# A change to a kernel

A Trainium2 kernel in raw Bass. Each change is traced through the code before it is run; then its result is given, and at the end why.

## The inputs

From the reference program:

~~~python
kernel_name = 'mk_flamingo_gated_d1_seqx_r4_7b7fe6'
~~~

The reference program's inputs, by name, type and shape:

~~~text
x: float32 [2, 1024, 256]
ctx_768: float32 [2, 154, 192]
g_xattn: float32 [1]
g_ffn: float32 [1]
L0_xattn_Wq: float32 [256, 1024]
L0_xattn_Wk: float32 [192, 1024]
L0_xattn_Wv: float32 [192, 1024]
L0_xattn_Wo: float32 [1024, 256]
L0_xattn_bo: float32 [256]
L0_ffn_ln_gamma: float32 [256]
L0_ffn_ln_beta: float32 [256]
L0_ffn_router_w: float32 [8, 256]
L0_ffn_gate_up_w: float32 [8, 1024, 256]
L0_ffn_down_w: float32 [8, 256, 512]
~~~

## The kernel

This version passes the check below. Parts that the changes do not touch are left out, as marked.

~~~python
from contextlib import ExitStack
import concourse.bass as bass
from concourse import mybir
ALU = mybir.AluOpType
ACT = mybir.ActivationFunctionType
F32 = mybir.dt.float32
F32R = mybir.dt.float32r
BF16 = mybir.dt.bfloat16
I32 = mybir.dt.int32
U32 = mybir.dt.uint32
U16 = mybir.dt.uint16
AX_X = mybir.AxisListType.X
P = 128
# ... lines 14 to 16 left out
def at_least(eng, sem, value):
    if not isinstance(value, int) or value > 0:
        eng.wait_ge(sem, value)
# ... lines 20 to 27 left out
def gated_xattn_moe(nc, x, ctxT, g_x, g_f, Wq, Wk, Wv, Wo, bo, gamma, beta, rwT, guT, dnT, out):
    B, SEQ, D = x.shape
    CD, NKB = ctxT.shape[1], ctxT.shape[2]
# ... lines 31 to 33 left out
    E = rwT.shape[1]
    FF2 = guT.shape[2]
    FF = FF2 // 2
    N = B * SEQ
    NT = N // P
    CK = CD // 2
    KD = D // P
    KF = FF // P
    HQ = 4
    UPT = H // HQ
    TPI, GPI = 4, 2
    UPI = UPT * TPI
    NI = NT // TPI
# ... lines 47 to 49 left out
    NBLK = -(-PW // P)
    LASTB = PW - (NBLK - 1) * P
# ... lines 52 to 54 left out
    REG = N + P
    MT = (2 * N - E) // P + E
    DUMMY = E * REG
    RW = D + 1
    RT = 2 * N // P // E
    LOOPS = MT // RT
# ... lines 61 to 76 stand in the diff
        def sem(name):
            return ctx.enter_context(nc.semaphore(name))
        bank = [ctx.enter_context(nc.psum_tensor(f"bank{n}", [P, 512], F32)) for n in range(8)]
        S_BANK, TA, TB, O_BANK, M_BANK = bank[0:2], bank[2], bank[3], bank[4:6], bank[6:8]
        V_BANK = [bank[4], bank[5], bank[2], bank[3]]
# ... lines 82 to 92 stand in the diff
            s[name] = [sem(f"s_{name}{k}") for k in range(n)]
        ident = sb("ident", [P, P])
        gx = sb("gx", [P, 1]); gf = sb("gf", [P, 1])
        tgx = sb("tgx", [P, 1]); tgf = sb("tgf", [P, 1])
        table = sb("table", [P, 2, MT], U16)
        order = sb("order", [P, E], U16)
        with ExitStack() as fctx:
            def fsb(name, shape, dt=F32):
                return fctx.enter_context(nc.sbuf_tensor(name, shape, dt))
            with ExitStack() as early:
                gu_raw = early.enter_context(nc.sbuf_tensor("gu_raw", [P, E, KD * FF2], F32))
            gu_lo = fsb("gu_lo", [P, E, KD * FF2], F32R)
            gu_hi = fsb("gu_hi", [P, E, KD * FF2], F32R)
            with ExitStack() as early:
                dn_raw = early.enter_context(nc.sbuf_tensor("dn_raw", [P, E, KF * D], F32))
            dn_lo = fsb("dn_lo", [P, E, KF * D], F32R)
            dn_hi = fsb("dn_hi", [P, E, KF * D], F32R)
            xq = [fsb(f"xq{n}", [P, RW]) for n in range(2)]
            tok = [fsb(f"tok{n}", [P, 1], U32) for n in range(2 * RT)]
# ... lines 112 to 121 stand in the diff
        def load_part(sp, rank, e, n):
            src, raw, first, count = ((guT, gu_raw, 0, 1), (guT, gu_raw, 1, 1), (dnT, dn_raw, 0, KF))[n]
# ... lines 124 to 126 left out
            sp.dma_start(raw[:, E - 1 - rank, first * CHUNK:(first + 1) * CHUNK].rearrange("p (c f) -> p c f", f=width), w).then_inc(s["w_in"][n], 16)
        def load_rows(sp, i, p, free=True):
            j = RT * i + p
            r = sp.value_load(table[0:1, 1, bass.ds(j, 1)] if not isinstance(j, int) else table[0:1, 1, j:j + 1], min_val=0, max_val=DUMMY // P)
            if free:
                sp.wait_ge(s["eT_ps"], j - 1)
                sp.wait_ge(s["e_tok"], j - 1)
            sp.dma_start(xq[p % 2][:, :], queue[bass.ds(r * P, P), :]).then_inc(s["xq_in"][p % 2], 16)
        CHUNKS = [(gu_raw, gu_hi, gu_lo, 0), (gu_raw, gu_hi, gu_lo, CHUNK), (dn_raw, dn_hi, dn_lo, 0)]
        def split_high(act, rank, n):
            act.wait_ge(s["w_in"][n], 16 * (rank + 1))
            raw, hi, _, col = CHUNKS[n]
            at = (slice(0, P), E - 1 - rank, slice(col, col + CHUNK))
            nc.scalar.copy(hi[at], raw[at]).then_inc(s["w_hi"], 1)
        def split_low(dve, rank, n):
            dve.wait_ge(s["w_hi"], 3 * rank + n + 1)
# ... lines 143 to 148 stand in the diff
            q_hi, q_lo = [None, None], [None, None]
            x1 = asb("x1", [P, NT, D])
            wo_hi = asb("wo_hi", [P, INNER // P, D], F32R)
# ... lines 152 to 166 left out
            gate = asb("gate", [P, 2, TPI]); pick1 = asb("pick1", [P, 2, TPI, E]); top = asb("top", [P, TPI, E]); topm = asb("topm", [P, TPI])
            chosen = asb("chosen", [P, TPI, E], BF16)
# ... lines 169 to 175 left out
            rank_j = asb("rank_j", [P, MT]); row_j = asb("row_j", [P, MT]); none_left = asb("none_left", [P, MT])
# ... lines 177 to 180 left out
            before = asb("before", [P, P], BF16)
# ... lines 182 to 199 left out
            rows = asb("rows", [P, 2, TPI, RW])
# ... lines 201 to 227 left out
            WARMING = 34
            JOB_SLOT = {0: 0, 1: 1, 2: 2, 4: 3, 5: 4}
# ... lines 230 to 235 stand in the diff
                return (r // 2) * (SEQ // P) + 2 * (i + k) + r % 2
            def two_tiles(i, b):
                first = b * (SEQ // P) + 2 * (i - 1)
# ... lines 239 to 241 left out
            def _(sp):
# ... lines 243 to 259 left out
                def send_output(i):
                    sp.wait_ge(s["out0"], 2 * (i + 1))
                    for b in range(B):
                        dst = out[bass.ds((b * (SEQ // P) + 2 * i) * P, 2 * P), :].rearrange("(t p) d -> p t d", p=P)
                        sp.dma_start(dst, out0[:, 2 * b:2 * b + 2, :]).then_inc(s["out0_q"], 16)
# ... lines 265 to 272 left out
                for p in range(2):
                    r = sp.value_load(lead_row[0:1, p:p + 1], min_val=0, max_val=DUMMY // P)
                    sp.dma_start(xq[p][:, :], queue[bass.ds(r * P, P), :]).then_inc(s["xq_in"][p], 16)
# ... lines 276 to 280 left out
                sp.wait_ge(s["scores"][1], UPI * NI)
                load_parts([(1, n) for n in range(3)])
                sp.wait_ge(s["table_a"], 1)
# ... lines 284 to 304 stand in the diff
                        load_rows(sp, i + (p + 2) // RT, (p + 2) % RT)
                for j in range(RT * LOOPS + 2, MT):
                    load_rows(sp, *divmod(j, RT))
            @block.gpsimd
            def _(pool):
# ... lines 310 to 351 left out
                for c in range(4):
                    part = slice(2 * c, 2 * c + 2)
# ... lines 354 to 356 left out
                def route_rstd(i, k, b):
                    two = slice(2 * b, 2 * b + 2)
                    pool.wait_ge(s[("stat1", "stat2")[k]][b], i)
                    nc.gpsimd.tensor_tensor(vare_b[:, k, two], mv_b[:, k, two, 1], eps[:, 0:2], ALU.add).then_inc(s["var"][2 * k + b], 1)
                    pool.wait_ge(s["var"][2 * k + b], i)
                    nc.gpsimd.tensor_tensor(rstd_b[:, k, two], vare_b[:, k, two], neg_half[:, 0:2], ALU.pow).then_inc(s["rstd"][2 * k + b], 1)
                def first_norm(i, b):
                    route_rstd(i, 0, b)
                    nc.gpsimd.drain()
                    two, shape = slice(2 * b, 2 * b + 2), [P, 2, D]
                    nc.gpsimd.tensor_tensor(xin[:, two, :], two_tiles(i, b), mv_b[:, 0, two, 0:1].to_broadcast(shape), ALU.subtract)
                    nc.gpsimd.drain()
                    nc.gpsimd.tensor_tensor(xin[:, two, :], xin[:, two, :], rstd_b[:, 0, two].unsqueeze(2).to_broadcast(shape), ALU.mult).then_inc(s["xin"][b], 1)
# ... lines 370 to 378 left out
                    nc.gpsimd.tensor_tensor(xf[:, two, :], xf[:, two, :], beta_b[:, :].unsqueeze(1).to_broadcast(shape), ALU.add).then_inc(s["xf"], 1)
# ... lines 380 to 435 left out
                def tokens(i, p):
                    j = RT * i + p
                    static = isinstance(j, int) and j < UNROLLED
                    pool.wait_ge(s["xq_in"][p % 2], 16 * ((RT // 2) * i + p // 2 + 1))
                    at_least(pool, s["e_idx"], j - 2 * RT + 1 if static else j - RT + 1)
                    nc.gpsimd.tensor_tensor(tok[j % (2 * RT) if static else p][:, :], xq[p % 2][:, D:RW].bitcast(U32), no_offset[:, :],
                                            ALU.add).then_inc(s["e_tok"], 1)
                def scatter_add(i, p):
                    j = RT * i + p
                    static = isinstance(j, int) and j < UNROLLED
                    pool.wait_ge(s["e_ysb"], j + 1)
                    pool.wait_ge(s["e_tok"], j + 1)
# ... lines 448 to 454 stand in the diff
                nc.gpsimd.drain()
                tokens(0, 0)
                tokens(0, 1)
                pool.wait_ge(s["rows_q"], 16 * 2 * TPI * (NI - 2))
                number_tokens(NI - 1)
                nc.gpsimd.drain()
                route_rstd(NI, 0, 0)
# ... lines 462 to 495 stand in the diff
                with pool.Fori(UNROLLED // RT, LOOPS) as i:
# ... lines 497 to 500 left out
                pool.wait_ge(s["e_add"], 16 * MT)
            @block.tensor
            def _(pe):
# ... lines 504 to 517 left out
                def group_job(g, par, k, banks, free):
                    at = M_BANK[banks[k]]
# ... lines 520 to 528 left out
                    else:
                        if k == 1:
                            pe.wait_ge(s["proj_sb"][0], g + 1)
                        for m in range(2):
                            pair = 2 * (k - 1) + m
                            cols = slice(pair * P, (pair + 1) * P)
# ... lines 535 to 568 left out
                def attend(i, u, waits=False):
# ... lines 570 to 576 left out
                    at = O_BANK[(u % UPT) // 2]
                    col0 = (u % 2) * HQ * DH
                    g = u % UPT
                    for b in range(NBLK):
                        rows = P if b < NBLK - 1 else LASTB
# ... lines 582 to 606 left out
                def turn_features(i, b):
                    pe.wait_ge(s["xf"], 2 * i - 1 + b)
                    for a in range(2 * KD):
                        last = nc.tensor.transpose((TA, TB)[b][:, a * P:(a + 1) * P],
                                                   xf[:, 2 * b + a // KD, (a % KD) * P:(a % KD + 1) * P], ident[:, :])
                    last.then_inc(s["xfT_ps"], 1)
                def router_logits(i, b, at):
# ... lines 614 to 618 left out
                    last.then_inc(s["logits"], 1)
                def rows_before(i):
                    pe.wait_ge(s["chosen"], i)
# ... lines 622 to 627 left out
                    for j in range(TPI):
                        last = nc.tensor.matmul(TB[:, LG0 + TPI * E:LG0 + (TPI + 1) * E], ones[:, :], chosen[:, j, :],
# ... lines 630 to 636 stand in the diff
                        for b in range(B):
                            turn_features(i, b)
# ... lines 639 to 645 stand in the diff
                    last = isinstance(i, int) and i == NI - 1
                    ahead = scores(i, u + 2) if not (last and u + 2 >= UPI) else iter(())
# ... lines 648 to 650 left out
                    if not first and u == TURN + 1:
                        for m in range(2):
# ... lines 653 to 659 stand in the diff
                        transpose_out(i, u)
                    next(ahead, None)
                    if not (first and u == 0):
# ... lines 663 to 682 left out
                def values(b, ms):
                    for m in ms:
                        n = b * (len(pieces) // 2) + m
                        at = V_BANK[n % 4]
# ... lines 687 to 690 left out
                        for a in range(2):
                            blk, j = pieces[2 * m + a]
                            lo = P + blk * P - j * NKB
# ... lines 694 to 745 left out
                def transpose_hidden(i, p):
                    j = RT * i + p
# ... lines 748 to 754 stand in the diff
                    pe.wait_ge(s["e_hT_lo"], j + 1)
                    at_least(pe, s["e_ysb"], j - 1)
# ... lines 757 to 762 left out
                    last.then_inc(s["e_y"], 1)
# ... lines 764 to 771 stand in the diff
                        pe.wait_ge(s["table"], 1)
# ... lines 773 to 785 stand in the diff
                    if more:
                        transpose_rows(i + (p + 1) // RT, (p + 1) % RT)
# ... lines 788 to 793 stand in the diff
                for u in range(UPI):
# ... lines 795 to 800 left out
                pe.wait_ge(s["w_lo"], 2)
                pe.wait_ge(s["exp"][0], UPI * NI)
# ... lines 803 to 820 left out
            def _(act):
# ... lines 822 to 828 left out
                def high_part(g, k, banks, par):
                    act.wait_ge(s["proj"][k], g + 1)
                    at = M_BANK[banks[k]]
# ... lines 832 to 848 left out
                def transposed_out(i, u):
                    half = (u % UPT) // 2
                    act.wait_ge(s["ot_ps"][half], TPI * i + u // UPT)
                    nc.scalar.copy(oT_hi[:, 4 * half:4 * half + 4, :].rearrange("p c t -> p (c t)"), O_BANK[half][:, :]).then_inc(s["ot_hi"][half], 1)
# ... lines 853 to 855 left out
                def router_exp(i):
                    act.wait_ge(s["lsh"], i)
                    nc.scalar.activation(ex[:, :, :], lsh[:, :, :], ACT.Exp).then_inc(s["ex"], 1)
                def slot(i, u):
                    first = isinstance(i, int) and i == 0
# ... lines 861 to 892 left out
                def rows_T(i, p):
                    j = RT * i + p
                    act.wait_ge(s["eT_ps"], j + 1)
                    at_least(act, s["e_up"], j)
                    nc.scalar.copy(xqT_hi[:, :, :].rearrange("p c t -> p (c t)"), XT_BANK[:, 0:KD * P]).then_inc(s["eT_hi"], 1)
# ... lines 898 to 905 stand in the diff
                    at_least(act, s["e_y"], j)
                    nc.scalar.copy(hidT_hi[:, :, :].rearrange("p c t -> p (c t)"), HT_BANK[:, :]).then_inc(s["e_hT_hi"], 1)
# ... lines 908 to 921 stand in the diff
                    nc.scalar.copy(xfT[:, 4:8, :].rearrange("p c t -> p (c t)"), TB[:, :]).then_inc(s["xfT_sb"][1], 1)
                def expert_slot(i, p, more=True):
                    j = RT * i + p
                    static = isinstance(j, int)
                    tile_before = (i - 1, RT - 1) if p == 0 else (i, p - 1)
                    hidden_T(*tile_before)
                    silu(i, p)
                    if static and j == 2:
                        turned_features(NI)
                    if static and j == 3:
# ... lines 932 to 958 stand in the diff
                    for p in range(RT):
                        expert_slot(i, p)
                for j in range(RT * LOOPS, MT):
# ... lines 962 to 965 left out
            def _(dve):
                v = nc.vector
                def then(ins):
                    v.drain()
                    return ins
# ... lines 971 to 988 left out
                def low_part(g, k, banks, par):
                    dve.wait_ge(s["proj_hi"][k], g + 1)
                    at = M_BANK[banks[k]]
# ... lines 992 to 1017 left out
                def transposed_out(i, u):
                    half = (u % UPT) // 2
                    part = slice(4 * half, 4 * half + 4)
                    dve.wait_ge(s["ot_hi"][half], TPI * i + u // UPT)
                    nc.vector.tensor_tensor(oT_lo[:, part, :].rearrange("p c t -> p (c t)"), O_BANK[half][:, :],
                                            oT_hi[:, part, :].rearrange("p c t -> p (c t)").bitcast(F32), ALU.subtract).then_inc(s["ot_sb"][half], 1)
# ... lines 1024 to 1037 left out
                def norm_stats(i, b):
# ... lines 1039 to 1041 left out
                    v.drain()
# ... lines 1043 to 1045 left out
                def first_norm(b):
                    dve.wait_ge(s["rstd"][b], NI)
                    for j in (2 * b, 2 * b + 1):
                        last = v.tensor_scalar(xin[:, j, :], pick(x1, tile_at(NI, j - TPI)), mv_b[:, 0, j, 0:1], rstd_b[:, 0, j:j + 1], ALU.subtract, ALU.mult)
                    last.then_inc(s["xin"][b], 1)
# ... lines 1051 to 1057 stand in the diff
                    for j in (2 * b, 2 * b + 1):
                        last = v.scalar_tensor_tensor(xf[:, j, :], xf[:, j, :], rstd_b[:, 1, j:j + 1], beta_b[:, :], ALU.mult, ALU.add)
                    last.then_inc(s["xf"], 1)
                def start_output(i, b):
                    two = slice(2 * b, 2 * b + 2)
                    at_least(dve, s["out0_q"], 32 * (i - 1))
                    v.scalar_tensor_tensor(out0[:, two, :], xin[:, two, :], tgf[:, 0:1], two_tiles(i, b), ALU.mult, ALU.add).then_inc(s["out0"], 1)
                def turned_features(i):
                    dve.wait_ge(s["xfT_ps"], 2 * i)
                    v.tensor_copy(xfT[:, 4:8, :].rearrange("p c t -> p (c t)"), TB[:, :]).then_inc(s["xfT_sb"][1], 1)
                def clamped_logits(i, at):
                    dve.wait_ge(s["logits"], 2 * i)
                    v.tensor_scalar(lg[:, :, :], at[:, LG0:LG0 + TPI * E].rearrange("p (t e) -> p t e", t=TPI),
                                    CLAMP, -CLAMP, ALU.min, ALU.max).then_inc(s["lg_read"], 1)
                def shifted_logits(i):
                    v.drain()
                    then(v.tensor_reduce(lmax[:, :], lg[:, :, :], AX_X, ALU.max))
                    v.tensor_tensor(lsh[:, :, :], lg[:, :, :], over_experts(lmax[:, :]), ALU.subtract).then_inc(s["lsh"], 1)
                def router_probs(i):
                    dve.wait_ge(s["ex"], i)
                    then(v.tensor_reduce(esum[:, :], ex[:, :, :], AX_X, ALU.add))
                    then(v.tensor_scalar(esum[:, :], esum[:, :], ROUTER_EPS, None, ALU.add))
                    then(v.reciprocal(erec[:, :], esum[:, :]))
# ... lines 1081 to 1087 stand in the diff
                    then(v.tensor_tensor(pick1[:, k, :, :], top[:, :, :], over_experts(topm[:, :]), ALU.is_equal))
                    if k == 0:
                        then(v.scalar_tensor_tensor(pr[1][:, :, :], pick1[:, 0, :, :], -4.0, pr[0][:, :, :], ALU.mult, ALU.add))
                    else:
                        v.tensor_tensor(chosen[:, :, :], pick1[:, 0, :, :], pick1[:, 1, :, :], ALU.add).then_inc(s["chosen"], 1)
                def count_rows(i):
                    dve.wait_ge(s["pos_ps"], i)
                    v.tensor_tensor(pos[:, :, :], TB[:, LG0:LG0 + TPI * E].rearrange("p (t e) -> p t e", t=TPI),
                                    base_cnt[:, :].unsqueeze(1).to_broadcast([P, TPI, E]), ALU.add)
                    v.drain()
                    v.tensor_tensor(base_cnt[:, :], base_cnt[:, :], TB[:, LG0 + TPI * E:LG0 + (TPI + 1) * E], ALU.add).then_inc(s["pos_read"], 1)
                def number_rows(i):
                    then(v.tensor_tensor(pos[:, :, :], pos[:, :, :], region0[:, :, :], ALU.add))
                    then(v.tensor_tensor(posm[:, :, :, :], pick1[:, :, :, :], pos[:, :, :].unsqueeze(1).to_broadcast([P, 2, TPI, E]), ALU.mult))
                    then(v.tensor_reduce(rowf[:, :, :], posm[:, :, :, :], AX_X, ALU.add))
                    v.tensor_copy(row[:, :, :], rowf[:, :, :]).then_inc(s["row_sb"], 1)
# ... lines 1104 to 1108 left out
                def route_step(i, u):
                    if u in (5, 6):
# ... lines 1111 to 1116 stand in the diff
                        choose(i, 1)
                    if u == COUNT + 1:
                        number_rows(i)
                def slot(i, u):
                    first = isinstance(i, int) and i == 0
# ... lines 1122 to 1124 left out
                        route_step_early(i, u)
                    ahead = maxima(i, u + 2) if not (last and u + 2 >= UPI) else iter(())
# ... lines 1127 to 1133 stand in the diff
                    dve.wait_ge(s["ptB"], UPI * i + u + 1)
                    nc.vector.tensor_copy(pT[u % 2][:, 3:5, :].rearrange("p b t -> p (b t)"), TB[:, 0:2 * P]).then_inc(s["ptB_sb"], 1)
# ... lines 1136 to 1142 left out
                    if w == 7 and not last:
# ... lines 1144 to 1153 stand in the diff
                        add_residual(i, u)
                for m in range(H // 2):
# ... lines 1156 to 1208 left out
                def rank_experts():
# ... lines 1210 to 1220 left out
                    then(v.tensor_scalar(out_tiles[:, :], cnti[:, :], least, None, ALU.max))
                def tiles_ahead(tiles_e, out_start):
# ... lines 1223 to 1228 stand in the diff
                    v.tensor_tensor(past[:, cols, :], slots, end[:, :].unsqueeze(1).to_broadcast(by_slot), ALU.is_ge)
                    then(v.tensor_tensor(within[:, cols, :], slots, start[:, :].unsqueeze(1).to_broadcast(by_slot), ALU.is_ge))
# ... lines 1231 to 1249 stand in the diff
                    then(v.tensor_tensor(end[:, :], start_a[:, :], full[:, :], ALU.add))
                    then(fill_slots(0, NA)).then_inc(s["table_a"], 1)
                    then(v.tensor_scalar(used[:, :], start_a[:, :], -1.0, float(NA), ALU.mult, ALU.add))
                    then(v.scalar_tensor_tensor(used[:, :], used[:, :], 0.0, full[:, :], ALU.max, ALU.min))
                def count_tiles():
# ... lines 1255 to 1260 left out
                def rows_T(i, p):
                    j = RT * i + p
                    dve.wait_ge(s["eT_hi"], j + 1)
                    nc.vector.tensor_tensor(xqT_lo[:, :, :].rearrange("p c t -> p (c t)"), XT_BANK[:, 0:KD * P],
                                            xqT_hi[:, :, :].rearrange("p c t -> p (c t)").bitcast(F32), ALU.subtract).then_inc(s["eT_lo"], 1)
                def gated(i, p):
# ... lines 1267 to 1273 stand in the diff
                    nc.vector.tensor_tensor(hidT_lo[:, :, :].rearrange("p c t -> p (c t)"), HT_BANK[:, :],
                                            hidT_hi[:, :, :].rearrange("p c t -> p (c t)").bitcast(F32), ALU.subtract).then_inc(s["e_hT_lo"], 1)
                def expert_slot(i, p, more=True):
# ... lines 1277 to 1338 stand in the diff
                    for p in range(RT):
# ... lines 1340 to 1345 left out
def kernel(**inputs):
# ... lines 1347 to 1355 left out
    B, SEQ, D = laid['x'].shape
# ... lines 1357 to 1366 left out
~~~

## The check

Each version is built for the chip and then run in the instruction-level simulator with its race detector on. The run must end, and the outputs must be finite and agree with the reference within bounds. A version can fail by a data race, a semaphore race, a deadlock, NaN or inf, wrong values, a read of memory that it has not written, or a refusal by the build. The simulator fills memory that was never written with NaN and refuses most reads of bytes that still belong to an earlier tile. The race detector takes semaphore waits and drains, with what follows from them, as order. Queue order serves between TensorE's matmuls and transposes, except in the row-tile case below; on another engine it does not order a compute instruction's write after an earlier compute instruction's read, whatever the distance. It also counts as data races, when nothing orders them, two engines on one PSUM bank and 32-partition quadrant, reads included; two matmuls from different row tiles of one tiling mode into one bank and quadrant; and two Pool instructions in which different Q7 cores both read or both write the same 16 partitions, the cores being counted from each operand's start partition. A wait on an engine's compute instruction covers its earlier compute instructions. Most reads of SBUF or PSUM bytes last written under another tensor's name are refused, padding included.

## Change 1, to the kernel above

~~~diff
--- before.py
+++ after.py
@@ -61,16 +61,15 @@
     CHUNK = KF * D
     GAPS = (96, 96, 136, 304)
     NA = 11
-    SENDS = 6
-    COUNT_SLOT = 7
+    COUNT_SLOT = 6
     UNROLLED = 24
-    NEEDED = {0: 0, 2: 1, 5: 2, 7: 3, 9: 4, 15: 5, 18: 6, 21: 7}
-    SPLITS = {0: ((1, 0), (1, 1)), 1: ((1, 2),), 2: ((2, 0),), 3: ((2, 1),), 4: ((2, 2),), 5: ((3, 0), (3, 1)), 6: ((3, 2),),
-              7: ((4, 0), (4, 1)), 8: ((4, 2),), 12: ((5, 0),), 13: ((5, 1),), 14: ((5, 2),), 15: ((6, 0),), 16: ((6, 1),), 17: ((6, 2),),
-              18: ((7, 0),), 19: ((7, 1),), 20: ((7, 2),)}
-    LOADS = {0: ((2, 0), (2, 1)), 1: ((2, 2),), 2: ((3, 0),), 3: ((3, 1),), 4: ((3, 2), (4, 0)), 5: ((4, 1),), 6: ((4, 2),),
-             9: ((5, 0),), 10: ((5, 1),), 11: ((5, 2),), 12: ((6, 0),), 13: ((6, 1),), 14: ((6, 2),),
-             15: ((7, 0),), 16: ((7, 1),), 17: ((7, 2),)}
+    FIRST_USE = {2: 1, 5: 2, 7: 3, 9: 4, 15: 5, 18: 6, 21: 7}
+    LOADS = {0: ((2, 0), (2, 1)), 1: ((2, 2), (3, 0)), 2: ((3, 1),), 3: ((3, 2),), 4: ((4, 0),), 5: ((4, 1),), 6: ((4, 2),),
+             9: ((5, 0), (5, 1)), 10: ((5, 2),), 12: ((6, 0), (6, 1)), 13: ((6, 2),), 15: ((7, 0), (7, 1)), 16: ((7, 2),)}
+    HIGHS = {1: ((1, 2), (2, 0)), 2: ((2, 1), (2, 2)), 3: ((3, 0),), 4: ((3, 1),), 5: ((3, 2),), 6: ((4, 0),), 7: ((4, 1),), 8: ((4, 2),),
+             11: ((5, 0),), 12: ((5, 1),), 13: ((5, 2),), 14: ((6, 0),), 15: ((6, 1),), 16: ((6, 2),), 17: ((7, 0),), 18: ((7, 1),), 19: ((7, 2),)}
+    LOWS = {1: ((1, 2),), 2: ((2, 0),), 3: ((2, 1), (2, 2), (3, 0)), 5: ((3, 1),), 6: ((3, 2), (4, 0)), 7: ((4, 1),), 9: ((4, 2),),
+            11: ((5, 0),), 12: ((5, 1),), 13: ((5, 2),), 14: ((6, 0),), 15: ((6, 1),), 16: ((6, 2),), 17: ((7, 0),), 18: ((7, 1),), 19: ((7, 2),)}
     with ExitStack() as ctx:
         def sb(name, shape, dt=F32):
             return ctx.enter_context(nc.sbuf_tensor(name, shape, dt))
@@ -82,11 +81,11 @@
         queue = nc.dram_tensor("expert_queue", [E * REG + P, RW], F32)
         s = {}
         for name in ("ones const ctx_in wv_in wq_in wo_in small_in tanh wq_hi wq_lo kp k_hi k_lo vp vdone "
-                     "out0 out0_q xf xfT_ps logits lg_read lsh ex chosen pos_ps pos_read row_sb rows_q gated pads_q "
+                     "out0 out0_q xf xfT_ps logits lg_read lsh ex chosen pos_ps pos_read row_sb rows_q gated pads_q picked "
                      "k_zero zero pads lead order table_a table rows_made zero_q wo_split "
                      "ptA ptB ptA_sb ptB_sb pv y y_sb "
                      "xstat xrstd xn xres "
-                     "w_hi w_lo eT_ps eT_hi eT_lo e_gate e_silu e_up e_hid e_hT_ps e_hT_hi e_hT_lo e_y e_ysb e_tok e_idx e_add").split():
+                     "w_hi w_lo w_lo_pool eT_ps eT_hi eT_lo e_gate e_silu e_up e_hid e_hT_ps e_hT_hi e_hT_lo e_y e_ysb e_tok e_idx e_add").split():
             s[name] = sem("s_" + name)
         for name, n in dict(x_in=4, wk_in=2, scores=2, smax=2, exp=2, o_sb=2, ot_ps=2, ot_hi=2, ot_sb=2, proj=5, proj_hi=5, proj_sb=5,
                             stat1=2, stat2=2, var=4, rstd=4, xin=2, xfT_sb=2, xq_in=2, w_in=3).items():
@@ -112,10 +111,10 @@
             to_row = fsb("to_row", [P, 1], U32); no_offset = fsb("no_offset", [P, 1], U32)
             xqT_hi = fsb("xqT_hi", [P, KD, P], F32R)
             xqT_lo = fsb("xqT_lo", [P, KD, P], F32R)
-            hid = [fsb(f"hid{n}", [P, FF]) for n in range(2)]
+            hid = fsb("hid", [P, FF])
             hidT_hi = fsb("hidT_hi", [P, KF, P], F32R)
             hidT_lo = fsb("hidT_lo", [P, KF, P], F32R)
-            yq = [fsb(f"yq{n}", [P, D]) for n in range(2)]
+            yq = [fsb(f"yq{n}", [P, D]) for n in range(RT)]
         G_BANK, U_BANK, XT_BANK, HT_BANK, Y_BANK = bank[0], bank[1], bank[6], bank[4], (bank[5], bank[7])
         def expert_at(sp, rank):
             return sp.value_load(order[0:1, rank:rank + 1] if isinstance(rank, int) else order[0:1, bass.ds(rank, 1)], min_val=0, max_val=E - 1)
@@ -143,6 +142,13 @@
             raw, hi, lo, col = CHUNKS[n]
             at = (slice(0, P), E - 1 - rank, slice(col, col + CHUNK))
             nc.vector.tensor_tensor(lo[at], raw[at], hi[at].bitcast(F32), ALU.subtract).then_inc(s["w_lo"], 1)
+        def split_low_pool(pool, rank, n):
+            pool.wait_ge(s["w_hi"], 3 * rank + n + 1)
+            raw, hi, lo, col = CHUNKS[n]
+            at = (slice(0, P), E - 1 - rank, slice(col, col + CHUNK))
+            nc.gpsimd.tensor_tensor(lo[at], raw[at], hi[at].bitcast(F32), ALU.subtract).then_inc(s["w_lo_pool"], 1)
+        def low_parts(rank, n):
+            return 3 * rank + n - (2 if rank > 0 else 0)
         with ExitStack() as actx:
             def asb(name, shape, dt=F32):
                 return actx.enter_context(nc.sbuf_tensor(name, shape, dt))
@@ -230,6 +236,8 @@
             JOB_BANK = [0, 1, 0, 0, 1]
             FIRST_BANK = [0, 1, 0, 1, 0]
             TURN, LOGIT, COUNT = 9, 10, 14
+            def count_unit(i):
+                return COUNT - 1 if isinstance(i, int) and i == NI - 1 else COUNT
             LG0 = 2 * P
             def tile_at(i, n):
                 k, r = divmod(n, TPI)
@@ -284,21 +292,24 @@
                 sp.wait_ge(s["rows_q"], 16 * 2 * (NT - TPI))
                 for j in range(UNROLLED):
                     if j + 2 == NA:
-                        send_output(NI - 1)
+                        sp.wait_ge(s["table"], 1)
+                        sp.wait_ge(s["rows_q"], 16 * 2 * NT)
+                        sp.wait_ge(s["pads_q"], 16 * E)
+                        sp.wait_ge(s["zero_q"], 32)
+                    load_rows(sp, *divmod(j + 2, RT))
+                    if j == 0:
+                        sp.wait_ge(s["pv"], UPI * NI)
+                    if j == 3:
+                        sp.wait_ge(s["y"], NT)
+                    if j == COUNT_SLOT + 1:
                         sp.wait_ge(s["pads"], 1)
                         for e in range(E):
                             first = sp.value_load(pad[0:1, e:e + 1], min_val=0, max_val=DUMMY - P)
                             sp.dma_start(queue[bass.ds(first, P), :], zrow[:, :]).then_inc(s["pads_q"], 16)
-                        sp.wait_ge(s["table"], 1)
-                        sp.wait_ge(s["rows_q"], 16 * 2 * NT)
-                        sp.wait_ge(s["pads_q"], 16 * E)
+                    if j == NA - 1:
+                        send_output(NI - 1)
+                    if j == NA + 1:
                         sp.wait_ge(s["out0_q"], 32 * NI)
-                        sp.wait_ge(s["zero_q"], 32)
-                    load_rows(sp, *divmod(j + 2, RT))
-                    if j == 2:
-                        sp.wait_ge(s["pv"], UPI * NI)
-                    if j == 4:
-                        sp.wait_ge(s["y"], NT)
                     load_parts(LOADS.get(j, ()))
                 with sp.Fori(UNROLLED // RT, LOOPS) as i:
                     for p in range(RT):
@@ -448,7 +459,7 @@
                     at_least(pool, s["e_add"], 16 * j)
                     nc.gpsimd.tensor_tensor(to_row[:, :], tok[j % (2 * RT) if static else p][:, :], no_offset[:, :], ALU.add).then_inc(s["e_idx"], 1)
                     nc.gpsimd.drain()
-                    nc.gpsimd.indirect_dma_start(out[:, :], bass.IndirectOffsetOnAxis(to_row[:, 0:1], 0), yq[p % 2][:, :], None,
+                    nc.gpsimd.indirect_dma_start(out[:, :], bass.IndirectOffsetOnAxis(to_row[:, 0:1], 0), yq[p][:, :], None,
                                                  compute_op=ALU.add).then_inc(s["e_add"], 16)
                 pool.wait_ge(s["xq_in"][0], 16)
                 nc.gpsimd.memset(no_offset[:, :], 0)
@@ -462,34 +473,39 @@
                 pool.wait_ge(s["gated"], 1)
                 send_rows(NI - 1, 0)
                 route_rstd(NI, 1, 0)
+                pool.wait_ge(s["gated"], 2)
                 send_rows(NI - 1, 1)
-                route_rstd(NI, 0, 1)
-                route_rstd(NI, 1, 1)
+                split_low_pool(pool, 1, 0)
+                split_low_pool(pool, 1, 1)
                 pool.wait_ge(s["rows_q"], 16 * 2 * (NT - TPI))
                 number_tokens(NI)
                 nc.gpsimd.drain()
+                route_rstd(NI, 0, 1)
+                tokens(0, 2)
+                route_rstd(NI, 1, 1)
                 pool.wait_ge(s["out0_q"], 32 * (NI - 1))
                 pool.wait_ge(s["zero_q"], 32)
                 def slot(i, p):
                     if not (isinstance(i, int) and RT * i + p + 2 >= MT):
                         tokens(i + (p + 2) // RT, (p + 2) % RT)
                     scatter_add(i, p)
-                for j in range(SENDS):
+                scatter_add(0, 0)
+                for j in range(1, COUNT_SLOT):
                     slot(*divmod(j, RT))
-                pool.wait_ge(s["gated"], 2)
-                tokens(*divmod(SENDS + 2, RT))
+                pool.wait_ge(s["gated"], 3)
+                tokens(*divmod(COUNT_SLOT + 2, RT))
                 send_rows(NI, 0)
-                tokens(*divmod(SENDS + 3, RT))
+                tokens(*divmod(COUNT_SLOT + 3, RT))
+                pool.wait_ge(s["gated"], 4)
                 send_rows(NI, 1)
-                tokens(*divmod(SENDS + 4, RT))
-                scatter_add(*divmod(SENDS, RT))
-                tokens(*divmod(SENDS + 5, RT))
-                scatter_add(*divmod(SENDS + 1, RT))
-                scatter_add(*divmod(SENDS + 2, RT))
-                tokens(*divmod(SENDS + 6, RT))
-                scatter_add(*divmod(SENDS + 3, RT))
-                scatter_add(*divmod(SENDS + 4, RT))
-                for j in range(SENDS + 5, UNROLLED):
+                scatter_add(*divmod(COUNT_SLOT, RT))
+                tokens(*divmod(COUNT_SLOT + 4, RT))
+                scatter_add(*divmod(COUNT_SLOT + 1, RT))
+                tokens(*divmod(COUNT_SLOT + 5, RT))
+                scatter_add(*divmod(COUNT_SLOT + 2, RT))
+                tokens(*divmod(COUNT_SLOT + 6, RT))
+                scatter_add(*divmod(COUNT_SLOT + 3, RT))
+                for j in range(COUNT_SLOT + 4, UNROLLED):
                     if j == NA:
                         pool.wait_ge(s["out0_q"], 32 * NI)
                     slot(*divmod(j, RT))
@@ -630,7 +646,7 @@
                                                 start=False, stop=(j == TPI - 1), skip_group_check=True)
                     last.then_inc(s["pos_ps"], 1)
                 def route_step(i, u):
-                    if u in (TURN, LOGIT, COUNT):
+                    if u in (TURN, LOGIT, count_unit(i)):
                         pe.wait_ge(s["ptB_sb"], UPI * i + u + 1)
                     if u == TURN:
                         pe.wait_ge(s["ptA_sb"], UPI * i + u + 1)
@@ -639,7 +655,7 @@
                     if u == LOGIT:
                         for b in range(B):
                             router_logits(i, b, TB)
-                    if u == COUNT:
+                    if u == count_unit(i):
                         rows_before(i)
                 def slot(i, u):
                     first = isinstance(i, int) and i == 0
@@ -653,7 +669,7 @@
                             pe.wait_ge(s["xfT_sb"][m], i)
                     if not first and u == LOGIT + 1:
                         pe.wait_ge(s["lg_read"], i)
-                    if not first and u == COUNT + 1:
+                    if not first and u == count_unit(i) + 1:
                         pe.wait_ge(s["pos_read"], i)
                     transpose_probs(i, u)
                     if u % 2 == 0 and not (first and u < UPT):
@@ -748,7 +764,7 @@
                     pe.wait_ge(s["e_hid"], j + 1)
                     at_least(pe, s["e_hT_lo"], j)
                     for c in range(KF):
-                        last = nc.tensor.transpose(HT_BANK[:, c * P:(c + 1) * P], hid[p % 2][:, c * P:(c + 1) * P], ident[:, :])
+                        last = nc.tensor.transpose(HT_BANK[:, c * P:(c + 1) * P], hid[:, c * P:(c + 1) * P], ident[:, :])
                     last.then_inc(s["e_hT_ps"], 1)
                 def down(i, p, rank):
                     j = RT * i + p
@@ -764,8 +780,9 @@
                 def expert_slot(i, p, more=True):
                     j = RT * i + p
                     static = isinstance(j, int)
-                    if static and j in NEEDED:
-                        pe.wait_ge(s["w_lo"], 3 * (NEEDED[j] + 1))
+                    if static and j in FIRST_USE:
+                        pe.wait_ge(s["w_lo"], low_parts(FIRST_USE[j], 2))
+                        pe.wait_ge(s["w_lo_pool"], 2)
                     if static and j == 2:
                         pe.wait_ge(s["table_a"], 1)
                     if static and j == NA:
@@ -773,13 +790,13 @@
                     rank = rank_of(i, p)
                     tile_before = (i - 1, RT - 1) if p == 0 else (i, p - 1)
                     transpose_hidden(*tile_before)
+                    if static and j == 3:
+                        turn_features(NI, 1)
                     up(i, p, rank, 0, G_BANK, "e_gate", "e_silu")
                     if static and j == 2:
                         turn_features(NI, 0)
                     if static and j == 3:
-                        turn_features(NI, 1)
                         router_logits(NI, 0, TA)
-                    if static and j == 4:
                         router_logits(NI, 1, TA)
                     if static and j == COUNT_SLOT:
                         rows_before(NI)
@@ -788,6 +805,8 @@
                     up(i, p, rank, 1, U_BANK, "e_up", "e_hid")
                     if static and j == 1:
                         pe.wait_ge(s["w_lo"], 3)
+                    if static and j - 1 in FIRST_USE:
+                        pe.wait_ge(s["w_lo"], low_parts(FIRST_USE[j - 1], 3))
                     if static and j == 2:
                         pe.wait_ge(s["y_sb"], NT)
                     down(*tile_before, rank_of(*tile_before))
@@ -898,8 +917,8 @@
                 def silu(i, p):
                     j = RT * i + p
                     act.wait_ge(s["e_gate"], j + 1)
-                    at_least(act, s["e_hT_ps"], j - 1)
-                    nc.scalar.activation(hid[p % 2][:, :], G_BANK[:, :], ACT.Silu).then_inc(s["e_silu"], 1)
+                    at_least(act, s["e_hT_ps"], j)
+                    nc.scalar.activation(hid[:, :], G_BANK[:, :], ACT.Silu).then_inc(s["e_silu"], 1)
                 def hidden_T(i, p):
                     j = RT * i + p
                     act.wait_ge(s["e_hT_ps"], j + 1)
@@ -908,14 +927,13 @@
                 def scaled(i, p):
                     j = RT * i + p
                     act.wait_ge(s["e_y"], j + 1)
-                    at_least(act, s["e_add"], 16 * (j - 1))
-                    nc.scalar.activation(yq[p % 2][:, :], Y_BANK[p % 2][:, 0:D], ACT.Copy, scale=tgf[:, 0:1]).then_inc(s["e_ysb"], 1)
-                def gated(i):
-                    act.wait_ge(s["chosen"], i)
+                    at_least(act, s["e_add"], 16 * (j - RT + 1))
+                    nc.scalar.activation(yq[p][:, :], Y_BANK[p % 2][:, 0:D], ACT.Copy, scale=tgf[:, 0:1]).then_inc(s["e_ysb"], 1)
+                def gated(i, k):
+                    act.wait_ge(s["picked"], 2 * (i - NI + 1) + k + 1)
                     act.wait_ge(s["rows_q"], 16 * 2 * TPI * (i - 1))
-                    for k in range(2):
-                        for j in range(TPI):
-                            last = nc.scalar.activation(rows[:, k, j, 0:D], xf[:, j, :], ACT.Copy, scale=gate[:, k, j:j + 1])
+                    for j in range(TPI):
+                        last = nc.scalar.activation(rows[:, k, j, 0:D], xf[:, j, :], ACT.Copy, scale=gate[:, k, j:j + 1])
                     last.then_inc(s["gated"], 1)
                 def second_features():
                     act.wait_ge(s["xfT_ps"], 2 * NI)
@@ -932,27 +950,27 @@
                         second_features()
                     if more:
                         rows_T(i + (p + 1) // RT, (p + 1) % RT)
+                    if static and j == 3:
+                        router_exp(NI)
+                    scaled(*tile_before)
                     if static:
-                        for part in SPLITS.get(j, ()):
+                        for part in HIGHS.get(j, ()):
                             split_high(act, *part)
-                    scaled(*tile_before)
-                    if static and j == 4:
-                        router_exp(NI)
-                    if static and j == COUNT_SLOT - 1:
-                        gated(NI)
+                    if static and j in (COUNT_SLOT - 1, COUNT_SLOT):
+                        gated(NI, j - COUNT_SLOT + 1)
                 for u in range(UPI):
                     slot(NI - 1, u)
                     if u in (10, 11, 12):
                         split_high(act, 0, u - 10)
-                    if u == 14:
-                        gated(NI - 1)
+                    if u in (13, 14):
+                        gated(NI - 1, u - 13)
                 rows_T(0, 0)
+                split_high(act, 1, 0)
                 transposed_out(NI, 0)
+                split_high(act, 1, 1)
+                transposed_out(NI, 2)
                 silu(0, 0)
-                transposed_out(NI, 2)
                 rows_T(0, 1)
-                for part in SPLITS[0]:
-                    split_high(act, *part)
                 for j in range(1, UNROLLED):
                     expert_slot(*divmod(j, RT))
                 with act.Fori(UNROLLED // RT, LOOPS) as i:
@@ -1051,7 +1069,7 @@
                     v.drain()
                 def second_norm(b):
                     dve.wait_ge(s["rstd"][2 + b], NI)
-                    dve.wait_ge(s["gated"], 1)
+                    dve.wait_ge(s["gated"], 2)
                     for j in (2 * b, 2 * b + 1):
                         v.scalar_tensor_tensor(xf[:, j, :], xin[:, j, :], mv_b[:, 1, j, 0:1], gamma_b[:, :], ALU.subtract, ALU.mult)
                     v.drain()
@@ -1081,7 +1099,10 @@
                     then(v.tensor_tensor(pr[0][:, :, :], ex[:, :, :], over_experts(erec[:, :]), ALU.mult))
                     then(v.tensor_scalar(pr[0][:, :, :], pr[0][:, :, :], ROUTER_EPS, 1.0, ALU.max, ALU.min))
                 def choose(i, k):
-                    then(v.tensor_reduce(gate[:, k, :], pr[k][:, :, :], AX_X, ALU.max))
+                    gates = v.tensor_reduce(gate[:, k, :], pr[k][:, :, :], AX_X, ALU.max)
+                    if isinstance(i, int) and i >= NI - 1:
+                        gates.then_inc(s["picked"], 1)
+                    v.drain()
                     then(v.tensor_tensor(top[:, :, :], pr[k][:, :, :], over_experts(gate[:, k, :]), ALU.is_ge))
                     then(v.tensor_tensor(top[:, :, :], top[:, :, :], tie_rank[:, :, :], ALU.mult))
                     then(v.tensor_reduce(topm[:, :], top[:, :, :], AX_X, ALU.max))
@@ -1111,6 +1132,11 @@
                         norm_stats(i, u - 5)
                     if u in (7, 8):
                         start_output(i, u - 7)
+                    if isinstance(i, int) and i == NI - 1:
+                        if u == LOGIT + 1:
+                            router_probs(i)
+                            choose(i, 0)
+                        return
                     if u == LOGIT + 2:
                         choose(i, 0)
                     if u == LOGIT + 3:
@@ -1127,7 +1153,7 @@
                     next(ahead, None)
                     if not first and u == LOGIT + 1:
                         shifted_logits(i)
-                    if not first and u == LOGIT + 2:
+                    if not first and not last and u == LOGIT + 2:
                         router_probs(i)
                     if u % 2 == 1 and not (first and u < 2):
                         scale_out(i, u - 2)
@@ -1144,10 +1170,18 @@
                         normalise(i + 1, u // 8)
                     if not first:
                         route_step(i, u)
-                        if u == COUNT:
+                        if u == count_unit(i):
                             count_rows(i)
                     if u % 2 == 0 and not (first and u < UPT):
                         transposed_out(i, u)
+                    if last and u == LOGIT + 2:
+                        choose(i, 1)
+                    if last and u == COUNT - 1:
+                        number_rows(i)
+                    if last and u == 15:
+                        rows_T(0, 0)
+                        norm_stats(NI, 0)
+                        first_table()
                     if w in JOB_SLOT and not (last and u >= 8):
                         low_part(g, JOB_SLOT[w], JOB_BANK, (u // 8 + 1) % 2)
                     if w % UPT == UPT - 1 and not (first and u < UPT):
@@ -1223,6 +1257,7 @@
                     then(v.tensor_tensor(at_rank[:, :, :], ahead_of[:, :, :], tiles_e[:, :].unsqueeze(1).to_broadcast(by_expert), ALU.mult))
                     then(v.tensor_reduce(out_start[:, :], at_rank[:, :, :], AX_X, ALU.add))
                 def fill_slots(first, count):
+                    full_slots = first == 0
                     by_slot = [P, count, E]
                     cols = slice(0, count)
                     slots = slot_no[:, first:first + count].unsqueeze(2).to_broadcast(by_slot)
@@ -1231,19 +1266,21 @@
                     v.tensor_reduce(rank_j[:, cols], past[:, cols, :], AX_X, ALU.add)
                     then(v.tensor_tensor(within[:, cols, :], within[:, cols, :], past[:, cols, :], ALU.subtract))
                     then(v.scalar_tensor_tensor(start[:, :], expert_no[:, :], -float(REG // P), start[:, :], ALU.mult, ALU.add))
-                    then(v.tensor_tensor(start[:, :], start[:, :], used[:, :], ALU.subtract))
+                    if not full_slots:
+                        then(v.tensor_tensor(start[:, :], start[:, :], used[:, :], ALU.subtract))
                     then(v.tensor_tensor(past[:, cols, :], slots, start[:, :].unsqueeze(1).to_broadcast(by_slot), ALU.subtract))
                     then(v.tensor_tensor(past[:, cols, :], past[:, cols, :], within[:, cols, :], ALU.mult))
                     then(v.tensor_reduce(row_j[:, cols], past[:, cols, :], AX_X, ALU.add))
-                    then(v.tensor_scalar(none_left[:, cols], rank_j[:, cols], float(E), float(DUMMY // P), ALU.is_ge, ALU.mult))
-                    then(v.tensor_tensor(row_j[:, cols], row_j[:, cols], none_left[:, cols], ALU.add))
+                    if not full_slots:
+                        then(v.tensor_scalar(none_left[:, cols], rank_j[:, cols], float(E), float(DUMMY // P), ALU.is_ge, ALU.mult))
+                        then(v.tensor_tensor(row_j[:, cols], row_j[:, cols], none_left[:, cols], ALU.add))
                     then(v.tensor_scalar(rank_j[:, cols], rank_j[:, cols], -1.0, float(E - 1), ALU.mult, ALU.add))
-                    then(v.tensor_scalar(rank_j[:, cols], rank_j[:, cols], 0.0, None, ALU.max))
+                    if not full_slots:
+                        then(v.tensor_scalar(rank_j[:, cols], rank_j[:, cols], 0.0, None, ALU.max))
                     v.tensor_copy(table[:, 0, first:first + count], rank_j[:, cols])
                     return v.tensor_copy(table[:, 1, first:first + count], row_j[:, cols])
                 def first_table():
                     v.drain()
-                    v.memset(used[:, :], 0.0)
                     tiles_of(base_cnt, full, 0)
                     tiles_ahead(full, start_a)
                     then(v.tensor_copy(start[:, :], start_a[:, :]))
@@ -1267,7 +1304,7 @@
                     j = RT * i + p
                     dve.wait_ge(s["e_silu"], j + 1)
                     dve.wait_ge(s["e_up"], j + 1)
-                    nc.vector.tensor_tensor(hid[p % 2][:, :], hid[p % 2][:, :], U_BANK[:, :], ALU.mult).then_inc(s["e_hid"], 1)
+                    nc.vector.tensor_tensor(hid[:, :], hid[:, :], U_BANK[:, :], ALU.mult).then_inc(s["e_hid"], 1)
                 def hidden_T(i, p):
                     j = RT * i + p
                     dve.wait_ge(s["e_hT_hi"], j + 1)
@@ -1277,62 +1314,58 @@
                     j = RT * i + p
                     static = isinstance(j, int)
                     hidden_T(*((i - 1, RT - 1) if p == 0 else (i, p - 1)))
-                    if static and j == 1:
-                        split_low(dve, *SPLITS[0][1])
-                        first_norm(1)
-                        norm_stats(NI, 1)
-                    if static and j == 6:
-                        choose(NI, 1)
+                    if static and j == 3:
+                        clamped_logits(NI, TA)
+                        shifted_logits(NI)
+                    if static and j == COUNT_SLOT:
+                        count_rows(NI)
+                        number_rows(NI)
                     gated(i, p)
                     if more:
                         rows_T(i + (p + 1) // RT, (p + 1) % RT)
+                    if static and j == COUNT_SLOT - 2:
+                        router_probs(NI)
+                        choose(NI, 0)
+                    if static and j == COUNT_SLOT - 1:
+                        choose(NI, 1)
                     if static and j == 2:
                         second_norm(1)
                     if static:
-                        for part in SPLITS.get(j, ()):
+                        for part in LOWS.get(j, ()):
                             split_low(dve, *part)
-                    if static and j == 4:
-                        clamped_logits(NI, TA)
-                        shifted_logits(NI)
-                    if static and j == 5:
-                        router_probs(NI)
-                        choose(NI, 0)
+                    if static and j == 1:
+                        first_norm(1)
+                        norm_stats(NI, 1)
                     if static and j == COUNT_SLOT:
-                        count_rows(NI)
-                        number_rows(NI)
                         then(v.tensor_tensor(padf[:, :], base_cnt[:, :], region0[:, 0, :], ALU.add))
                         then(v.tensor_copy(pad[:, :], padf[:, :])).then_inc(s["pads"], 1)
+                    if static and j == COUNT_SLOT + 1:
+                        count_tiles()
+                    if static and j == COUNT_SLOT + 2:
+                        then(fill_slots(NA, MT - NA)).then_inc(s["table"], 1)
+                    if static and j == COUNT_SLOT + 4:
                         start_output(NI, 0)
                         start_output(NI, 1)
-                    if static and j == COUNT_SLOT + 1:
-                        count_tiles()
-                        then(fill_slots(NA, MT - NA)).then_inc(s["table"], 1)
                 for u in range(UPI):
+                    if u == 14:
+                        rank_experts()
+                        first_norm(0)
                     slot(NI - 1, u)
                     if u == 6:
                         find_lead()
-                    if u in (10, 11):
-                        split_low(dve, 0, u - 10)
-                    if u == 13:
-                        first_norm(0)
-                        norm_stats(NI, 0)
-                    if u == 14:
-                        split_low(dve, 0, 2)
-                    if u == 15:
-                        rank_experts()
-                rows_T(0, 0)
+                    if u in (10, 12):
+                        split_low(dve, 0, (u - 10) // 2)
                 dve.wait_ge(s["zero"], 1)
                 scale_out(NI, -1)
                 transposed_out(NI, 0)
                 block_stats(NI, 2)
                 transposed_out(NI, 2)
-                first_table()
                 gated(0, 0)
                 rows_T(0, 1)
+                split_low(dve, 0, 2)
                 second_norm(0)
                 add_residual(NI, 3)
                 block_stats(NI, 3)
-                split_low(dve, *SPLITS[0][0])
                 for j in range(1, UNROLLED):
                     expert_slot(*divmod(j, RT))
                 with dve.Fori(UNROLLED // RT, LOOPS) as i:
~~~

### Trace

Step 1. The hunks in order.
- Constants: SENDS goes, COUNT_SLOT becomes 6, NEEDED becomes FIRST_USE, SPLITS becomes HIGHS and LOWS, and LOADS moves earlier.
- Semaphores `picked` and `w_lo_pool` are new.
- `hid` goes from two buffers to one, `yq` from 2 to RT.
- `split_low_pool`, `low_parts` and `count_unit` are new.
- SP: waits on pv, y, table, pads, out0_q and zero_q move, as does `send_output`.
- Pool: scatter uses `yq[p]`, the prologue is reordered, and the tokens/scatter list around `send_rows(NI, ...)` is rewritten.
- PE: `count_unit`, single `hid`, weight waits, `turn_features(NI, 1)` earlier.
- ACT: silu, scaled, `gated(i, k)`, HIGHS.
- DVE: choose increments `picked`, last-iteration routing is earlier, `rows_T(0, 0)` sits in slot 15, `fill_slots` has a full case, LOWS.

Step 2. Sizes. `load_parts` ranks reach 7, so E = 8. `G_BANK[:, :]` gives FF = 512, and 2*KD*128 columns of one bank give D = 256. `yq` ring use and `divmod(j, RT)` fit RT = 4. `hid` shrinks by 2048 B per partition and `yq` grows by 2 x 1024 B. The total does not change.

Step 3. Weight counts. `w_lo` on DVE: rank 0 gives 3, (1,2) gives 4, (2,0) 5, then 8 after slot 3, 9 after slot 5, 11 after slot 6, 12 after slot 7, 13 after slot 9. `low_parts(1, 2)` = 3 with `w_lo_pool` 2; `low_parts(1, 3)` = 4; `low_parts(2, 2)` = 6; `low_parts(3, 2)` = 9; `low_parts(4, 2)` = 12; `low_parts(4, 3)` = 13. Each equals the parts needed. In PE slot 10 the wait for 13 needs DVE slot 9's split, which needs only `rows_T` of tile 10, transposed in PE slot 9. HIGHS lists the parts in rank order, so `3 * rank + n + 1` matches. Counts agree through to (7,2).

Step 4. Loads into recycled attention memory. (3,0) now goes in SP slot 1, after the pv wait at j == 0. (3,2) goes in slot 3, after the y wait in the same slot. (5,0), (5,1) and (5,2) go before the out0_q wait at j == 12. What those bytes hold in attention depends on allocations left out, so nothing is claimed.

Step 5. `hid` single. `at_least(act, s["e_hT_ps"], j)` holds silu(j) until tile j-1 is transposed, and `gated` waits e_silu and e_up. For `yq[p]`, `scaled(j)` waits e_add for 16*(j-3), so scatter j-4 has landed. Both rings hold.

Step 6. `picked`. choose(NI-1, 0), (NI-1, 1), (NI, 0), (NI, 1) give 1 to 4. `2 * (i - NI + 1) + k + 1` gives the same 1 to 4. `gated` then counts 1 to 4; `send_rows` of NI waits 3 and 4, and `second_norm` waits 2, so both readers of the old `xf` have finished. This is consistent.

Step 7. Last attention iteration. PE counts at unit 13, DVE chooses k = 1 in slot 12, `count_rows` follows `route_step` in slot 13, and PE waits pos_read at 14. `number_rows` follows a drain in `count_rows`. Could `row` still be read by the send of NI-2? `send_rows` is left out, so this stays open. `rows_T(0, 0)` now precedes `add_residual(NI-1, 15)`. It would hang if PE's transpose waited for that residual; the PE lines are left out, and the old tail had PE transpose before `scale_out(NI, -1)`. No hang is shown.

Step 8. `fill_slots` without clamps for the first 11 slots. With N = 2048 three quarters of the rows, 3072, are counted, leaving at least (3072 - 8*127)/128 = 16 full tiles, so no empty slot exists among 11. `used` is written before its first read in the second fill.

Step 9. Pool tile order. The prologue takes tokens 0, 1, 2, then `scatter_add(0, 0)`. `for j in range(1, COUNT_SLOT)` runs slots 1 to 5: tokens 3 to 7, scatters 1 to 5. Then come tokens 8, send, tokens 9, send, scatter 6, tokens 10, scatter 7, tokens 11, scatter 8, `tokens(*divmod(COUNT_SLOT + 6, RT))` = tokens 12, scatter 9. Next `for j in range(COUNT_SLOT + 4, UNROLLED)` starts at j = 10, and slot(10) calls `tokens(i + (p + 2) // RT, (p + 2) % RT)`. With i = 2, p = 2 that is tokens(3, 0), tile 12 again. The old list ended with scatter 10 and its loop began at 11, giving tokens 13. Tile 12 is therefore taken twice here, while scatters remain 6, 7, 8, 9, 10.

Step 10. What does the repeat do? Both calls wait `xq_in[0]` for 16*(2*3+0+1) = 112 and read `xq[0][:, D:RW]`. The first raises e_tok to 13, the second to 14. SP slot 12 runs load_rows for tile 14: it waits eT_ps >= 13 and e_tok >= 13, then writes `xq[0]` by DMA. The first tokens(12) satisfies e_tok. eT_ps 13 comes from PE's transpose of row 12 in PE slot 11. Does that wait on Pool passing its second tokens(12)? ACT's `scaled` asks for only 16*(j-3) of e_add, 112 for tile 10, which scatter 6 covers. Nothing printed makes SP wait for the repeat. Pool's second read of `xq[0]` and the DMA write of tile 14 are unordered.

Step 11. The excess persists. Tile 15's load into `xq[1]` waits e_tok >= 14, which the repeat already gives, so tokens(13), the true reader of `xq[1]`, may still be pending. The same happens for each later tile: the DMA may overwrite the token column before Pool copies it. Order from eT_ps covers PE's read only. The e_tok increments all come from Pool in order, so this is a data race on `xq` and not a semaphore race.

Step 12. Does something stop earlier? An extra increment only loosens waits, so it makes no hang. The Pool wait out0_q 32*NI at j == 11 is fed by `send_output` in SP slot 10 from DVE slot 10, whose inputs do not need scatter 11. The extra call raises the count and removes no wait.

Step 13. Weighing. The unordered `xq` accesses are present on every schedule in the happens-before sense. Wrong token numbers would be a consequence, behind the detector. The open items of steps 4 and 7 are only possible, and the first two would also be races. The forecast is that the race detector stops this version at the `xq` reload.

Verdict before the run: it fails with a data race (chance of passing: 4 in 100).

### Result

The version failed with a data race.

~~~text
RaceCondition: Single-core race (core 0)
WRITE(xq0) without proper synchronization with prior op READ(xq0) which is Pool instruction #231, but this WRITE is only synchronized with Pool instructions through #228. The current op is SDMA packets on HWDGE queue of SP (qSPDynamicHW) engines 0,1,2,3,4,5,6,7,8,9,10,11,12,13,14,15 (#67 on engine 0).
Prior Instruction I-1659 :  PL TensorTensor wait:S[s_e_idx]>=5 out=[dt.uint32@tok4_set:[[1, 128], [1, 1]]] in=[dt.uint32@xq0_set+256:[[257, 128], [1, 1]], dt.uint32@no_offset_set:[[1, 128], [1, 1]]] op=AluOpType.add  update:S[s_e_tok]++1
Current Instruction I-758 :  SP DMACopy out=[dt.float32@xq0_set:[[257, 128], [1, 257]], R64[SP_bcreg0_lo:SP_bcreg0_hi]] in=[dt.float32@expert_queue_set:R[SP_tmp_756][[257, 128], [1, 257]], R64[SP_bcreg0_lo:SP_bcreg0_hi]] queue=qSPDynamicHW mode=Copy oob_is_err=True cce_op=AluOpType.bypass single_packet=False ant_dge_precooked=True  update:S[s_xq_in0]+=16
~~~

## Trying a fix

Step 10 of the trace found this: Pool #231 reads `xq0` into `tok4` after `s_e_idx` >= 5 = 12 - 8 + 1, so it is the repeated tokens of tile 12. The SP write is ordered only through #228, and the explicit call duplicates the one in `slot(10)`.

~~~diff
--- before.py
+++ after.py
@@ -504,5 +504,4 @@
                 tokens(*divmod(COUNT_SLOT + 5, RT))
                 scatter_add(*divmod(COUNT_SLOT + 2, RT))
-                tokens(*divmod(COUNT_SLOT + 6, RT))
                 scatter_add(*divmod(COUNT_SLOT + 3, RT))
                 for j in range(COUNT_SLOT + 4, UNROLLED):
~~~

Scatter 8 and scatter 9 are now followed by slot 10, which takes tokens 12 once, so e_tok equals the tile count again and each reload waits for its true reader. Scatter 9 needs tile 9's output, not tokens 12; SP asks for e_tok 13 only before loading tile 14, so no cycle appears. The earlier weight loads over recycled attention memory could still hide a second race. Chance of passing: 84 in 100.

The patched version passed the check.

The run confirms that counting tile 12 once removes the race and that no other fault shows in the check; the patched version was not run on a chip. The patch cures the fault, adds no wait and gives up only the early place of `tokens` for tile 12, now after scatter 9. Adding scatter 10 to the list and starting the loop at `COUNT_SLOT + 5` would be another place to mend.

## Why change 1 failed

The rule comes from the message and the code: the overwrite must wait for the last read, and the wait for `j - 1` stands for the reads here because each tile is meant to be counted once. Before the change the list ended with scatter 10 and the loop began at 11, so each tile raised `e_tok` once, and the wait for `j - 1` covered the last read of the buffer. A chip would be exposed too (not run): by the code's semaphores, the DMA may replace the token column before Pool copies it, and rows would then be added at wrong tokens.

The trace in hindsight. The forecast was right. Step 9 decided it by listing the calls up to the loop at j = 10, and step 10 named the right pair of accesses. Step 3's "needs only `rows_T` of tile 10" is too narrow: DVE slot 9's split also follows `gated` of tile 9 and waits for `w_hi` 15. Both are fed before PE slot 10's wait, the first by PE slot 9 and the second by ACT slot 8, so no hang follows. Step 8 takes N = 2048 without deriving it; the value is not printed, but `RT = 2 * N // P // E` with RT = 4 and E = 8 supports it. Steps 4 and 7 left doubts on omitted lines (attention memory under the early loads, `row` against the send, the place of PE's transpose). The patched version keeps those lines and passes, so the check finds no fault there. The trace named no separate second fault; step 11's later tiles are the same one, gone with the call.

To carry over. When a hand-unrolled list hands over to a loop that works some tiles ahead, write out the tile of every call across the seam; a repeated call also puts the semaphore that frees its buffer one count ahead.
